# A change to a kernel

A Trainium2 kernel in raw Bass. Each change is traced through the code before it is run; then its result is given, and at the end why.

## The inputs

The reference program's inputs, by name, type and shape:

~~~text
x: float32 [128, 64, 128]
ctx_1024: float32 [128, 64, 128]
mask_BxSxS2_bf0: bool [128, 64, 64]
L0_attn_Wq: float32 [128, 128]
L0_attn_bq: float32 [128]
L0_attn_Wk: float32 [128, 128]
L0_attn_bk: float32 [128]
L0_attn_Wv: float32 [128, 128]
L0_attn_bv: float32 [128]
L0_attn_Wo: float32 [128, 128]
L0_attn_bo: float32 [128]
L0_xattn_Wq: float32 [128, 128]
L0_xattn_Wk: float32 [128, 128]
L0_xattn_Wv: float32 [128, 128]
L0_xattn_Wo: float32 [128, 128]
L0_ffn_W1: float32 [8, 512, 128]
L0_ffn_W2: float32 [8, 128, 512]
L0_ffn_Wr: float32 [8, 128]
~~~

## The kernel

This version passes the check below. Parts that the changes do not touch are left out, as marked.

~~~python
import numpy as np
import concourse.bass as bass
from concourse import mybir
from contextlib import ExitStack
F32, F16, BF16, U8, U32, I32 = (mybir.dt.float32, mybir.dt.float16, mybir.dt.bfloat16, mybir.dt.uint8, mybir.dt.uint32, mybir.dt.int32)
ACT = mybir.ActivationFunctionType
ALU = mybir.AluOpType
AX = mybir.AxisListType
B, S, D = 128, 64, 128
TOK = B * S
P = 128
NT = TOK // P
GT = 4
GTOK = GT * P
G = NT // GT
GB = GTOK // S
HB = GB // 2
E, DFF, FC = 8, 512, 4
# ... lines 19 to 22 left out
BIG = float(2.0 ** 100)
PAIRS = [(a, b) for a in range(E) for b in range(a + 1, E)]
# ... lines 25 to 29 left out
PT = 2 * GT
NPAIR = G // 2
# ... lines 32 to 35 left out
class Layer:
    def __init__(self, name, heads, cross, w):
        self.name, self.cross = name, cross
        self.dk = D // heads
        self.quads = heads // 4
        self.nh = self.quads * 2
# ... lines 42 to 44 left out
        self.last_classes = list(self.class_slots.values())[-1]
# ... lines 46 to 49 left out
SELF = Layer("self", 8, False, (0, 1, 2, 3))
CROSS = Layer("cross", 16, True, (4, 5, 6, 7))
# ... lines 52 to 61 left out
def units(layer):
    return [(u // 2, u % 2) for u in range(layer.nh)]
def program(nc, x, ctx_in, mask, wstack, biases, w12, wr, const, out):
    ctx = ExitStack()
    with ctx:
# ... lines 67 to 70 left out
        X = sb("X", [P, NT, D], F32)
        ident = sb("ident", [P, P], F32)
# ... lines 73 to 87 left out
        negI = sb("negI", [P, P], BF16)
# ... lines 89 to 104 left out
        vz = {}
        for la in (SELF, CROSS):
            vz[la.name] = [sb(f"vz_{la.name}{i}", [P, 2, GT * la.quads, 2, 2, la.dk + 1], F32) for i in range(2)]
# ... lines 108 to 130 left out
        vz_flat = [v[:].rearrange("p a n b c e -> p (a n b c e)") for v in vz["self"]]
# ... lines 132 to 136 left out
        left, same = (bfull[:, n * PT * E:(n + 1) * PT * E].rearrange("p (t e) -> p t e", e=E) for n in range(2))
        best, first, next_best, second, lesser, both, key = (Wf[:].rearrange("p w d -> p (w d)")[:, 11 * NT + PT * n:11 * NT + PT * (n + 1)] for n in range(7))
        LG = Wf[:].rearrange("p w d -> p (w d)")[:, 10 * NT:10 * NT + PT * E].rearrange("p (t e) -> p t e", e=E)
        tab = bfull[:, 2 * PT * E:2 * PT * E + (2 * NC + 5) * NP].rearrange("p (n c) -> p n c", c=NP)
        gap, turned, ranks, odds, share, gate0, gate1, shift, base = (
# ... lines 142 to 151 left out
        Xw = X[:].rearrange("p t d -> p (t d)")
# ... lines 153 to 161 left out
        kz = {la.name: [[home[:, (m + n) * 4 * GTOK:(m + n + 1) * 4 * GTOK].rearrange("p (b c s) -> p b c s", b=GB, c=4) for n in range(2)]
                        for m in (0, 2)] for la, home in ((SELF, XTa[:]), (CROSS, wst[:].bitcast(F16)))}
# ... lines 164 to 180 left out
        pool_ready, prep, wh_done, w_scaled, w_high, w_low, w_split = (
            sem(n) for n in "pool_ready prep wh_done w_scaled w_high w_low w_split".split())
# ... lines 183 to 186 left out
        NAMES = ("xs xt xh xl ct ch cl q qh ql k kh klo kl kz v vh s mx inj ex t ph pv rc nm at ah al o zz st mv rs fin").split()
        sems = {la.name: {n: sem(f"{la.name}_{n}") for n in NAMES} for la in (SELF, CROSS)}
        r_xt, r_xh, r_xl, r_lg, r_hr, r_lr, r_pick, r_m, r_s, r_rank, r_r, r_prod, r_keep, r_ex, r_pos, r_lot, r_word, r_tab, r_id, r_count, cleared = (sem(n) for n in (
            "r_xt r_xh r_xl r_lg r_hr r_lr r_pick r_m r_s r_rank r_r r_prod r_keep r_ex r_pos r_lot r_word r_tab r_id r_count cleared".split()))
# ... lines 191 to 216 left out
        def tiles_of_pair(p):
            return bass.ds(p * PT, PT)
# ... lines 219 to 223 left out
        def table_of(g):
            return CHUNKS.index(g - 2) - 1 if isinstance(g, int) and g > 2 and g - 2 in CHUNKS else None
        def halves(la, pair, width):
            start = 4 * 512 + pair % 2 * 512 if la.cross else 5 * 512 - HB * width
# ... lines 228 to 230 left out
        def vdst(la, i, b2_, jp):
            return vz[la.name][i][S * jp:S * jp + S, b2_, :, jp, :, 0:la.dk]
        @block.sync
        def _(sp):
            sp.dma_start(ident[:], const[:, 0:P]).then_inc(ld_w, 16)
            sp.dma_start(X[:, 0:GT, :], x_v[0]).then_inc(ld_x[0], 16)
# ... lines 237 to 241 left out
            sp.dma_start(X[:, GT:2 * GT, :], x_v[1]).then_inc(ld_x[1], 16)
            with sp.Fori(1, G // 2) as j:
                for i in range(2):
                    wait_apart(sp, ld_x[i], 16 * j, ld_x[i], 16)
                    sp.dma_start(X[:, bass.ds((2 * j + i) * GT, GT), :], x_v[bass.ds(2 * j + i, 1)].rearrange("o p t d -> p (o t) d")).then_inc(ld_x[i], 16)
            for i in range(2):
                sp.dma_start(piece[i], w12[:, i * PIECE:(i + 1) * PIECE]).then_inc(ld_piece[i], 16)
            sp.wait_ge(pool_ready, POOL_READY)
# ... lines 250 to 258 left out
            sc = sems["cross"]
# ... lines 260 to 289 left out
            load_rows(0, 0)
            for k in range(2, 4):
                load(k, k)
            load_rows(1, 1)
            for i in range(2):
                load_places(i, i)
            turn(0, 0)
            with sp.Fori(0, (NJ - 3) // 2) as j:
                turn(2 * j + 1, 1)
                turn(2 * j + 2, 0)
            again(NJ - 2, 1)
        @block.gpsimd
        def _(pool):
# ... lines 303 to 316 stand in the diff
                        for par in range(2):
                            nc.gpsimd.memset(v[S * jp:S * jp + S, par, :, jp, :, la.dk:la.dk + 1], WS).then_inc(pool_ready, 1)
            def stage(g, i, done, transposed):
                if not isinstance(g, int) or g >= 2:
                    wait_apart(pool, transposed, g - 1, pool_ready, POOL_READY)
                nc.gpsimd.tensor_copy(xs[i][:], X[:, bass.ds(g * GT, GT), :]).then_inc(done, 1)
            def inv_std(g, stats_done, before, done):
                wait_apart(pool, stats_done, g + 1, pool_ready, POOL_READY)
                nc.gpsimd.tensor_scalar(ve[:], mv[:, :, 1], EPS, None, ALU.add).then_inc(var_eps, 1)
                pool.wait_ge(var_eps, before + g + 1)
                nc.gpsimd.tensor_tensor(rstd[:], ve[:], mhalf[:], ALU.pow).then_inc(done, 1)
            def convert(g, i):
                wait_apart(pool, ld_m[i], 16 * (g - i) + 32, pool_ready, POOL_READY)
                if not isinstance(g, int) or g >= 2:
                    wait_apart(pool, sems["cross"]["s"], (g - 1) * CROSS.nh, pool_ready, POOL_READY)
                nc.gpsimd.tensor_copy(mbf[i][:], mraw[i][:]).then_inc(mask_done, 1)
            def split(g, i):
                high, low = (whl.rearrange("p (c h d) -> p c h d", h=2, d=P)[:, :, n, :] for n in range(2))
                src = piece[i].rearrange("p (c d) -> p c d", d=P)
                wait_apart(pool, ld_piece[i], 8 * (g - i) + 16, pool_ready, POOL_READY)
                nc.gpsimd.tensor_scalar(src, src, WS, None, ALU.mult).then_inc(w_scaled, 1)
                wait_apart(pool, w_scaled, g + 1, pool_ready, POOL_READY)
                nc.gpsimd.tensor_copy(high, src).then_inc(w_high, 1)
                wait_apart(pool, w_high, g + 1, pool_ready, POOL_READY)
                nc.gpsimd.tensor_tensor(low, src, high, ALU.subtract).then_inc(w_low, 1)
                wait_apart(pool, w_low, g + 1, pool_ready, POOL_READY)
                nc.gpsimd.tensor_copy(W12[:, bass.ds(g * 2 * PIECE, 2 * PIECE)], whl).then_inc(w_split, 1)
            def low_rows(h):
                wait_apart(pool, r_hr, h + 1, pool_ready, POOL_READY)
                nc.gpsimd.tensor_tensor(xhl[:, tiles_of(h), D:2 * D], X[:, tiles_of(h), :], xhl[:, tiles_of(h), 0:D], ALU.subtract).then_inc(r_lr, 1)
            def running(p):
                wait_apart(pool, r_m, p + 1, pool_ready, POOL_READY)
                for t in range(PT):
                    tile = M16[:, tiles_of_pair(p), :][:, t, :]
                    if t:
                        wait_apart(pool, r_s, PT * p + t, pool_ready, POOL_READY)
                        nc.gpsimd.tensor_tensor(S16[:, t, :], S16[:, t - 1, :], tile, ALU.add).then_inc(r_s, 1)
                    elif first_group(p):
                        nc.gpsimd.tensor_copy(S16[:, 0, :], tile).then_inc(r_s, 1)
                    else:
                        wait_apart(pool, r_rank, p, pool_ready, POOL_READY)
                        nc.gpsimd.tensor_tensor(S16[:, 0, :], S16[:, PT - 1, :], tile, ALU.add).then_inc(r_s, 1)
# ... lines 359 to 370 left out
            def attention(la, before, next_opening):
                s = sems[la.name]
                def ahead(g, i):
                    if not la.cross:
                        wait_apart(pool, ld_x[i], 8 * (g - i) + 16, pool_ready, POOL_READY)
                    stage(g, i, s["xs"], s["xt"])
                def opening():
                    if la.cross:
                        pool.wait_ge(sems["self"]["xt"], G)
                        pool.wait_ge(sems["self"]["fin"], 2)
# ... lines 381 to 384 left out
                def body(g, i, follow, p):
                    route = la.cross and not (isinstance(g, int) and g < 2)
                    if la.cross and isinstance(g, int) and g >= first_tables:
                        late_body(g, i, follow, p)
                        return
                    if route:
                        low_rows(g - 2)
                    if follow >= 2:
                        ahead(g + 2, i)
                    if not la.cross and follow == 0:
                        next_opening()
                    if not first_group(g):
                        inv_std(g - 1, s["mv"], before, s["rs"])
                    if la.cross and follow >= 2:
                        convert(g + 2, i)
                    if route and i == 1:
# ... lines 401 to 403 left out
                def late_body(g, i, follow, p):
                    for u in range(la.nh):
                        pool.wait_ge(s["t"], g * la.nh + u + 1)
                        if u == slot(la, "HIGH"):
                            low_rows(g - 2)
                        if u == slot(la, "HIGH") + 1 and follow >= 2:
                            ahead(g + 2, i)
                        if u == slot(la, "O") + 2:
                            inv_std(g - 1, s["mv"], before, s["rs"])
                            if follow >= 2:
# ... lines 414 to 417 left out
                def groups():
# ... lines 419 to 422 left out
                    inv_std(G - 1, s["mv"], before, s["rs"])
                return opening, groups
            pool.wait_ge(pool_ready, POOL_READY)
            next_opening, next_groups = attention(CROSS, G, None)
            _, groups = attention(SELF, 0, next_opening)
            groups()
            pool.wait_ge(sems["self"]["fin"], G)
# ... lines 430 to 434 left out
            def take(j, i):
                wait_apart(pool, ld_r[i], 8 * (j - i) + 16, pool_ready, POOL_READY)
                nc.gpsimd.tensor_tensor(xa[i], row16[i][:, :, 0:D], row16[i][:, :, D:2 * D], ALU.add).then_inc(f_xs, 1)
            def give(j, i, more):
                inv_std(j, f_mv, 2 * G, f_rs)
                wait_apart(pool, f_rs, j + 1, pool_ready, POOL_READY)
                nc.gpsimd.tensor_tensor(nmr[:], mneg[:], rstd[:], ALU.mult).then_inc(f_nm, 1)
                wait_apart(pool, ld_i[i], 8 * (j - i) + 16, pool_ready, POOL_READY)
                for k in range(4):
                    if k == 2 and more:
                        take(j + 2, i)
                    if k % 2 == 0:
                        wait_apart(pool, f_fin, 2 * j + k // 2 + 2, pool_ready, POOL_READY)
# ... lines 448 to 462 left out
        def _(pe):
# ... lines 464 to 468 left out
            def attention(la):
                s = sems[la.name]
                us = units(la)
                W = 4 * (la.dk + 1)
                def XT(g, i):
# ... lines 474 to 477 left out
                    for t in range(GT):
                        m = nc.tensor.transpose(M0[:, t * P:(t + 1) * P], xs[i][:, t, :], ident[:])
                    m.then_inc(s["xt"], 1)
                def CT(g, i):
# ... lines 482 to 484 left out
                    for t in range(GT):
                        m = nc.tensor.transpose(M1[:, t * P:(t + 1) * P], cin[i][:, t, :], ident[:])
                    m.then_inc(s["ct"], 1)
                def proj(out_, w, r, bias, done):
                    m = three(out_, (Wh[:, w, :], Wl[:, w, :]), r, stop=bias is None)
                    if bias is not None:
                        m = nc.tensor.matmul(out_, b2[:, bias * D:(bias + 1) * D], ones2[:], start=False, stop=True)
                    m.then_inc(done, 1)
                def Qp(g, i):
                    pe.wait_ge(s["xl"], g + 1)
# ... lines 495 to 511 left out
                def scores(g, u, i):
                    n = g * la.nh + u
# ... lines 514 to 532 left out
                def less_max(g, u):
                    pe.wait_ge(s["mx"], g * la.nh + u + 1)
                    nc.tensor.matmul(SC[u % 2][:].rearrange("p (r k) -> p r k", k=S), negI[:],
                                     mx[u % 2][:].unsqueeze(2).to_broadcast([P, 8, S]),
                                     start=False, stop=True, skip_group_check=True).then_inc(s["inj"], 1)
                def flip(g, u, i):
                    n = g * la.nh + u
                    pe.wait_ge(s["ex"], n + 1)
                    wait(pe, s["ph"], n - 1)
                    for b in range(HB):
                        m = nc.tensor.transpose(TB[u % 2][:, b * P:(b + 1) * P], pr[u % 2][:, b * P:(b + 1) * P], ident[:])
                    m.then_inc(s["t"], 1)
                def values(g, u, i, early=None):
                    n = g * la.nh + u
                    quad, half = us[u]
                    pe.wait_ge(s["ph"], n + 1)
                    if u % 2 == 0:
                        wait(pe, s["nm"], g * (la.nh // 2) + u // 2 - (1 if la.cross else 0))
                    dst = halves(la, u // 2, W)[:, u % 2 * HB * W:]
                    if early:
                        early()
                    if u == 0:
                        pe.wait_ge(s["vh"], g + 1)
                    for b in range(HB):
                        bb = half * HB + b
                        c = slice(b * P, (b + 1) * P)
                        v = vz[la.name][i][:, bb % 2, (bb // 2) * la.quads + quad].rearrange("p j c d -> p (j c d)")
                        m = nc.tensor.matmul(dst[:, b * W:(b + 1) * W], pt[u % 2][:, c], v, start=True, stop=True)
                    m.then_inc(s["pv"], 1)
                def AT(g, i):
                    pe.wait_ge(s["nm"], (g + 1) * (la.nh // 2))
                    pe.wait_ge(s["klo"], min(g + 3, G) if isinstance(g, int) else g + 3)
                    for t in range(GT):
                        m = nc.tensor.transpose(M1[:, t * P:(t + 1) * P], at[i][:, t, :], ident[:])
# ... lines 567 to 575 left out
                def RT(h, vh):
                    pe.wait_ge(s["fin"], h + 1)
                    pe.wait_ge(s["vh"], vh)
                    wait(pe, r_xl, h)
                    if isinstance(h, int):
                        for t in range(GT):
                            m = nc.tensor.transpose(M0[:, t * P:(t + 1) * P], X[:, h * GT + t, :], ident[:])
# ... lines 583 to 597 left out
                def rank(p, dst):
                    pe.wait_ge(r_s, PT * (p + 1))
                    flat = dst[:, 0:PT * NP]
                    nc.tensor.matmul(flat, tri[:], M16[:, tiles_of_pair(p), :].rearrange("p t c -> p (t c)"), start=True, stop=False, skip_group_check=True)
                    m = nc.tensor.matmul(flat, ones2[:, 0:P], S16.rearrange("p t c -> p (t c)"), start=False, stop=True, skip_group_check=True)
                    m.then_inc(r_rank, 1)
                def body(g, i, follow, p):
                    first = first_group(g)
                    route = la.cross and not (isinstance(g, int) and g < 2)
                    ranked = la.cross and i == 0 and not (isinstance(g, int) and g < 4)
                    for u in range(la.nh):
                        flip(g, u, i)
                        if ranked and u == slot(la, "RANK"):
                            values(g, u - 1, i, lambda: rank(p - 2, lead[0]))
                        elif route and u == slot(la, "LG"):
                            def narrow():
                                if table_of(g) is not None:
                                    count(lead[1][:, GT * E:])
                                logits(g - 2, lead[1])
                            values(g, u - 1, i, narrow)
                        elif u > 0:
                            values(g, u - 1, i)
                        elif not first:
                            values(g - 1, la.nh - 1, 1 - i)
                        if u + 1 < la.nh:
                            less_max(g, u + 1)
                        elif follow:
                            less_max(g + 1, 0)
                        if u + 2 < la.nh:
                            scores(g, u + 2, i)
                        elif follow:
                            scores(g + 1, u + 2 - la.nh, 1 - i)
                        if follow:
                            if u == slot(la, "QK"):
                                Qp(g + 1, 1 - i)
                                Kp(g + 1, 1 - i)
                            if u == slot(la, "V"):
                                Vp(g + 1, 1 - i)
                        if u == slot(la, "AT") and not first:
                            AT(g - 1, 1 - i)
                        if u == slot(la, "O") and not first:
                            O(g - 1, 1 - i)
                        if route and u == slot(la, "RT"):
                            RT(g - 2, g + 2 if not isinstance(g, int) else min(g + 2, G))
                        if follow >= 2:
                            if u == slot(la, "XT"):
                                XT(g + 2, i)
                            if la.cross and u == slot(la, "CT"):
                                CT(g + 2, i)
                def opening(last_values, last_out):
                    XT(0, 0)
                    pe.wait_ge(prep, PREP if la.cross else FIRST)
                    if la.cross:
                        pe.wait_ge(sems["self"]["zz"], G - 1)
# ... lines 652 to 660 left out
                    if la.cross:
                        pe.wait_ge(sems["self"]["zz"], G)
# ... lines 663 to 666 left out
                def last_values():
                    values(G - 1, la.nh - 1, 1)
# ... lines 669 to 671 left out
                def closing():
# ... lines 673 to 675 left out
                    pe.wait_ge(r_s, PT * (NPAIR - 1))
                    count(last_rk[0][:, PT * NP:])
                    rank(NPAIR - 2, last_rk[0])
# ... lines 679 to 682 left out
                    pe.wait_ge(r_s, PT * NPAIR)
                    count(last_rk[1][:, PT * NP:])
                    rank(NPAIR - 1, last_rk[1])
                return opening, lambda: over_groups(la, pe, body), closing if la.cross else (last_values, last_out)
            pe.wait_ge(ld_w, 96)
            pe.wait_ge(pool_ready, 2)
            opening, groups, last = attention(SELF)
            opening(None, None)
            groups()
            opening, groups, closing = attention(CROSS)
            opening(*last)
# ... lines 694 to 738 left out
            def turn(j, half, word, last):
                base = offsets(word, 0)
                for k in range(4):
                    i, q, follow = 4 * j + k, 4 * half + k, not (last and k == 3)
                    if k == 3 and follow:
                        word = carried()
                    if follow:
# ... lines 746 to 750 left out
                    if k == 1 and not last:
# ... lines 752 to 758 left out
            first = offsets(word, 0)
            for e in range(2):
                up(0, e, first)
# ... lines 762 to 768 left out
        def _(act):
            act.wait_ge(ld_w, 96)
            nc.scalar.activation(Wh[:], Wf[:], ACT.Copy, scale=WS).then_inc(wh_done, 1)
            def attention(la):
                s = sems[la.name]
# ... lines 774 to 785 left out
                def classes(g, i, part):
                    act.wait_ge(s["qh"], g + 1)
                    act.wait_ge(s["kh"], g + 1)
                    for c in part:
                        src, dst, c = (qh, qzh[i], c) if c < 4 else (kh, kz[la.name][0][i], c - 4)
                        k = la.masks + c + (0 if src is qh else 4)
                        m = nc.scalar.activation(dst[:, :, c, :], src[:].rearrange("p (b s) -> p b s", b=GB), ACT.Copy,
                                                 scale=cst[:, k:k + 1])
                    if part == la.last_classes:
# ... lines 795 to 801 left out
                def ex(g, u):
                    act.wait_ge(s["inj"], g * la.nh + u + 1)
                    nc.scalar.activation(pr[u % 2][:], SC[u % 2][:], ACT.Exp).then_inc(s["ex"], 1)
                def ph(g, u):
                    act.wait_ge(s["t"], g * la.nh + u + 1)
                    nc.scalar.activation(pt[u % 2][:], TB[u % 2][:], ACT.Copy).then_inc(s["ph"], 1)
                def ah(g):
                    act.wait_ge(s["at"], g + 1)
                    nc.scalar.activation(ath[:], M1[:], ACT.Copy).then_inc(s["ah"], 1)
                def high_rows(h):
                    act.wait_ge(s["fin"], h + 1)
                    nc.scalar.activation(xhl[:, tiles_of(h), 0:D], X[:, tiles_of(h), :], ACT.Copy).then_inc(r_hr, 1)
                def rh(h):
                    act.wait_ge(r_xt, h + 1)
                    wait(act, r_lg, h)
                    nc.scalar.activation(rth, M0[:], ACT.Copy).then_inc(r_xh, 1)
                def odds_of(c):
                    act.wait_ge(r_m, CHUNKS[c + 1] // 2)
                    nc.scalar.activation(odds[:, chunk(c)], gap[:, chunk(c)], ACT.Exp, scale=IWS).then_inc(r_ex, 1)
# ... lines 821 to 833 stand in the diff
                        if u == slot(la, "AT") and not first_group(g):
                            ah(g - 1)
                        if route and u == slot(la, "HIGH"):
                            high_rows(g - 2)
                        if route and u == slot(la, "RT"):
                            rh(g - 2)
                        if follow >= 2:
                            if u == slot(la, "XT"):
                                xh(g + 2, i)
                            if la.cross and u == slot(la, "CT"):
                                ch(g + 2, i)
                        if follow and u in la.class_slots:
                            classes(g + 1, 1 - i, la.class_slots[u])
                        if follow and u == slot(la, "VH"):
                            vh(g + 1, 1 - i)
                def opening(last_out):
                    first_part, *parts_left = la.class_slots.values()
# ... lines 851 to 859 left out
                    for part in parts_left:
                        classes(0, 0, part)
                    if not la.cross:
                        act.wait_ge(pool_ready, POOL_READY)
# ... lines 864 to 870 left out
                def closing():
# ... lines 872 to 874 left out
                    odds_of(NC - 2)
                    rh(G - 1)
                    high_rows(G - 1)
                    odds_of(NC - 1)
                return opening, lambda: over_groups(la, act, body), closing if la.cross else last_out
            opening, groups, last_out = attention(SELF)
            opening(None)
            groups()
            opening, groups, closing = attention(CROSS)
# ... lines 884 to 886 left out
            def out_fin(j, half, pair):
                if pair == 0:
                    act.wait_ge(f_nm, j + 1)
                for k in (2 * pair, 2 * pair + 1):
# ... lines 891 to 914 left out
        @block.vector
        def _(dve):
            links = [0]
            def link(ins):
                links[0] += 1
                ins.then_inc(prep, 1)
                dve.wait_ge(prep, links[0])
            dve.wait_ge(ld_w, 96)
            dve.wait_ge(pool_ready, 1)
            link(nc.vector.tensor_scalar(bh[:], bf, WS, None, ALU.mult))
            link(nc.vector.scalar_tensor_tensor(out=bl, in0=bf, scalar=WS, in1=bh[:], op0=ALU.mult, op1=ALU.subtract))
            link(nc.vector.tensor_scalar(bf, bl, ident[0:2, 1:2], None, ALU.mult))
# ... lines 927 to 933 stand in the diff
                link(nc.vector.scalar_tensor_tensor(out=Wrl[:], in0=Wrf[:], scalar=WS, in1=Wrh[:], op0=ALU.mult, op1=ALU.subtract))
                link(nc.vector.tensor_scalar(bigI[:], ident[:], -BIG, None, ALU.mult))
                link(nc.vector.tensor_copy(ident16[:], ident[:]))
                link(nc.vector.tensor_copy(tri[:], cst[:, 24:24 + P]))
                link(nc.vector.tensor_copy(place[:, 0:NJ], cst[:, NX - NJ:NX]))
                assert links[0] == PREP
                nc.vector.memset(ones_c, 1.0).then_inc(r_r, 1)
            def attention(la):
                s = sems[la.name]
                us = units(la)
                W = 4 * (la.dk + 1)
                def low(dst, psum, high, scale, done):
                    nc.vector.scalar_tensor_tensor(out=dst, in0=psum, scalar=scale, in1=high, op0=ALU.mult, op1=ALU.subtract).then_inc(done, 1)
                def xl(g, i):
                    dve.wait_ge(s["xh"], g + 1)
                    nc.vector.tensor_tensor(xtl[i][:], M0[:], xth[i][:], ALU.subtract).then_inc(s["xl"], 1)
                def cl(g, i):
                    dve.wait_ge(s["ch"], g + 1)
                    nc.vector.tensor_tensor(ctl[i][:], M1[:], cth[i][:], ALU.subtract).then_inc(s["cl"], 1)
# ... lines 953 to 957 left out
                def classes(g, i, part):
                    dve.wait_ge(s["ql"], g + 1)
                    dve.wait_ge(s["klo"], g + 1)
                    for c in part:
                        src, dst, c = (ql, qzl[i], c) if c < 4 else (kl, kz[la.name][1][i], c - 4)
                        k = la.masks + c + (0 if src is ql else 4)
                        m = nc.vector.tensor_scalar(dst[:, :, c, :], src[:].rearrange("p (b s) -> p b s", b=GB),
                                                    cst[:, k:k + 1], None, ALU.mult)
                    if part == la.last_classes:
                        m.then_inc(s["kl"], 1)
                def top(g, u):
                    n = g * la.nh + u
                    dve.wait_ge(s["s"], n + 1)
                    nc.vector.tensor_reduce(mx[u % 2][:], SC[u % 2][:].rearrange("p (r k) -> p r k", k=S), AX.X, ALU.max).then_inc(s["mx"], 1)
                def norm(g, u, i):
                    quad, half = us[u]
                    many = 2 * HB
                    dve.wait_ge(s["pv"], g * la.nh + u + 1)
                    n = g * (la.nh // 2) + u // 2
# ... lines 977 to 982 left out
                    for c in range(2):
                        for b2_ in range(2):
# ... lines 985 to 988 left out
                            m = nc.vector.tensor_tensor(dst, src, r, ALU.mult)
                    m.then_inc(s["nm"], 1)
                def al(g):
                    dve.wait_ge(s["ah"], g + 1)
                    nc.vector.tensor_tensor(atl[:], M1[:], ath[:], ALU.subtract).then_inc(s["al"], 1)
                def xg(g):
                    return X[:, bass.ds(g * GT, GT), :]
                def stats(g):
                    dve.wait_ge(s["o"], g + 1)
                    nc.vector.scalar_tensor_tensor(out=z[:], in0=M1[:].rearrange("p (t d) -> p t d", t=GT), scalar=IWS, in1=xg(g),
                                                   op0=ALU.mult, op1=ALU.add).then_inc(s["zz"], 1)
                    dve.wait_ge(s["zz"], g + 1)
                    layer_stats(s["st"], s["mv"], g)
                def finish(g):
                    layer_norm(s["rs"], g, xg(g), s["fin"])
                def rl(h):
                    dve.wait_ge(r_xh, h + 1)
                    nc.vector.tensor_tensor(rtl, M0[:], rth, ALU.subtract).then_inc(r_xl, 1)
                def body(g, i, follow, p):
                    first = first_group(g)
                    route = la.cross and not (isinstance(g, int) and g < 2)
                    ranked = la.cross and i == 0 and not (isinstance(g, int) and g < 4)
                    c_now = table_of(g) if la.cross else None
                    tables = c_now is not None
                    for u in range(la.nh):
                        if u == slot(la, "O") + 1 and not first:
                            stats(g - 1)
                        if ranked and u == slot(la, "RANK") + 1:
                            dve.wait_ge(s["pv"], g * la.nh + u)
                            of_class(p - 2, lead[0])
                        if route and u == slot(la, "LG") + 1:
                            dve.wait_ge(s["pv"], g * la.nh + u)
                            if tables:
                                whole(c_now, lead[1][:, GT * E:])
                            keep(g - 2, i, p - 1, lead[1])
                        if u % 2 == 0:
                            if u > 0:
                                norm(g, u - 1, i)
                            elif not first:
                                norm(g - 1, la.nh - 1, 1 - i)
                        if u + 2 < la.nh:
                            top(g, u + 2)
                        elif follow:
                            top(g + 1, u + 2 - la.nh)
                        if follow:
                            if u == slot(la, "QK"):
# ... lines 1035 to 1041 stand in the diff
                        if ranked and u == slot(la, "RANK") + 1:
                            own_rank(p - 2)
                        if tables and u == slot(la, "LG") + 1:
                            capacity(c_now)
                            place_rows(c_now, 0)
                        if tables and u == slot(la, "LG") + 2 and parts(c_now) > 1:
                            place_rows(c_now, 1)
                        if route and u == slot(la, "RT"):
                            rl(g - 2)
                        if follow >= 2:
                            if u == slot(la, "XT"):
                                xl(g + 2, i)
                            if la.cross and u == slot(la, "CT"):
# ... lines 1055 to 1078 stand in the diff
                        cl(1, 1)
                    top(0, 0)
                    top(0, 1)
# ... lines 1082 to 1088 stand in the diff
                    last["al"]()
                    of_class(NPAIR - 2, last_rk[0])
                    whole(NC - 2, last_rk[0][:, PT * NP:])
                    own_rank(NPAIR - 2)
                    after_rows(NC - 2)
                    last["stats"]()
                    gates_of(NC - 2)
                    last["finish"]()
                    keep(G - 2, 0, NPAIR - 1, last_lg[0])
                    capacity(NC - 2)
                    rl(G - 1)
# ... lines 1100 to 1106 stand in the diff
                    whole(NC - 1, last_rk[1][:, PT * NP:])
                    own_rank(NPAIR - 1)
                    capacity(NC - 1)
                    place_rows(NC - 1, 0)
                    words()
                return opening, lambda: over_groups(la, dve, body), closing if la.cross else last
            def layer_stats(st_sem, mv_sem, g):
                for t in range(GT):
                    m = nc.vector.bn_stats(st[:, t, :], z[:, t, :])
                m.then_inc(st_sem, 1)
                wait_apart(dve, st_sem, g + 1, prep, PREP)
                for t in range(GT):
                    m = nc.vector.bn_aggr(mv[:, t, :], st[:, t, :])
                m.then_inc(mv_sem, 1)
            def layer_norm(rs_sem, g, dst, done):
                dve.wait_ge(rs_sem, g + 1)
                for t in range(GT):
                    m = nc.vector.tensor_scalar(dst[:, t, :], z[:, t, :], mv[:, t, 0:1], rstd[:, t:t + 1], ALU.subtract, ALU.mult)
                m.then_inc(done, 1)
            low_index = cst[:, 16:24].unsqueeze(1).to_broadcast([P, PT, E])
            o = 24 + P
            code, steps = cst[:, o:o + NP], cst[:, o + NP:o + (NC + 1) * NP]
            lane_rows = cst[:, o + (NC + 1) * NP:o + (NC + 1) * NP + 1]
            room, start, more, shifted, ones_c = (tab[:, n] for n in range(5))
            ends = [tab[:, 5 + c] for c in range(NC)]
            past = tab[:, 5 + NC]
# ... lines 1133 to 1140 stand in the diff
                        ins.then_inc(r_m, 1)
# ... lines 1142 to 1156 stand in the diff
                then(nc.vector.tensor_tensor(turned[:, tiles_of_pair(p)], first, second, ALU.is_gt))
                then(nc.vector.tensor_tensor(lesser, first, second, ALU.min))
                then(nc.vector.tensor_tensor(both, first, second, ALU.add))
                then(nc.vector.scalar_tensor_tensor(out=key, in0=lesser, scalar=float(E - 1), in1=both, op0=ALU.mult, op1=ALU.add))
                then(nc.vector.tensor_tensor(M16[:, tiles_of_pair(p), :], key.unsqueeze(2).to_broadcast([P, PT, NP]),
                                             code.unsqueeze(1).to_broadcast([P, PT, NP]), ALU.is_equal), True)
                assert steps_done[0] == PICKS + 1
            def running_on(p):
                dve.wait_ge(r_m, p + 1)
                dve.wait_ge(r_rank, p)
                for t in range(PT):
                    if t:
                        dve.wait_ge(r_s, PT * p + t)
                    nc.vector.tensor_tensor(S16[:, t, :], S16[:, (t - 1) % PT, :], M16[:, PT * p + t, :], ALU.add).then_inc(r_s, 1)
            def keep(h, i, p, src):
                dve.wait_ge(r_lg, h + 1)
                wait(dve, r_m, p)
                nc.vector.tensor_copy(LG[:, i * GT:(i + 1) * GT, :], by_expert(src)).then_inc(r_keep, 1)
            def of_class(p, src):
                dve.wait_ge(r_rank, p + 1)
                dve.wait_ge(r_r, p + 1)
                nc.vector.tensor_tensor(product, M16[:, tiles_of_pair(p), :], by_class(src), ALU.mult).then_inc(r_prod, 1)
            def whole(c, src):
                dve.wait_ge(r_count, c + 1)
                link(nc.vector.tensor_scalar(blocks, totals(src), float(P - 1), None, ALU.add))
            def own_rank(p):
                dve.wait_ge(r_prod, p + 1)
                nc.vector.tensor_reduce(ranks[:, tiles_of_pair(p)], product, AX.X, ALU.add).then_inc(r_r, 1)
            def gates_of(c):
# ... lines 1186 to 1188 left out
                link(nc.vector.tensor_scalar(q, o, 1.0, WS, ALU.add, ALU.mult))
                link(nc.vector.reciprocal(q, q))
                link(nc.vector.scalar_tensor_tensor(out=w, in0=o, scalar=1.0, in1=turned[:, ts], op0=ALU.subtract, op1=ALU.mult))
                link(nc.vector.scalar_tensor_tensor(out=gates[:, ts, 0], in0=w, scalar=1.0, in1=q, op0=ALU.add, op1=ALU.mult))
                link(nc.vector.tensor_tensor(w, o, w, ALU.subtract))
                link(nc.vector.tensor_tensor(gates[:, ts, 1], w, q, ALU.mult))
            def capacity(c):
                link(nc.vector.tensor_scalar(blocks, blocks, 7, None, ALU.arith_shift_right))
                if c == 0:
                    link(nc.vector.tensor_scalar(room, blocks, float(P), None, ALU.mult))
                    link(nc.vector.tensor_tensor_scan(ends[0], ones_c, room, 0.0, ALU.mult, ALU.add))
                    link(nc.vector.tensor_tensor(start, ends[0], room, ALU.subtract))
                else:
                    link(nc.vector.tensor_scalar(shifted, blocks, float(P), None, ALU.mult))
                    link(nc.vector.tensor_tensor(more, shifted, room, ALU.subtract))
                    link(nc.vector.tensor_tensor_scan(past, ones_c, more, 0.0, ALU.mult, ALU.add))
                    link(nc.vector.tensor_scalar(ends[c], past, ends[c - 1][:, NP - 1:NP], None, ALU.add))
                    link(nc.vector.tensor_tensor(more, ends[c], shifted, ALU.subtract))
                    link(nc.vector.tensor_tensor(more, more, start, ALU.subtract))
            def after_rows(c):
# ... lines 1209 to 1211 left out
                link(nc.vector.tensor_tensor(past, past, more, ALU.mult))
                link(nc.vector.tensor_tensor(start, start, past, ALU.add))
                link(nc.vector.tensor_copy(room, shifted))
            def place_rows(c, part):
                n = (chunk(c).stop - chunk(c).start) // parts(c)
                ts = slice(chunk(c).start + part * n, chunk(c).start + (part + 1) * n)
# ... lines 1218 to 1220 left out
                if c == 0:
                    link(nc.vector.tensor_tensor(f, M16[:, ts, :], wide(start), ALU.mult))
                else:
                    link(nc.vector.tensor_tensor(f, ranks[:, ts].unsqueeze(2).to_broadcast([P, n, NP]), wide(room), ALU.is_ge))
                    link(nc.vector.tensor_tensor(f, f, wide(more), ALU.mult))
                    link(nc.vector.tensor_tensor(f, f, wide(start), ALU.add))
                    link(nc.vector.tensor_tensor(f, f, M16[:, ts, :], ALU.mult))
                link(nc.vector.tensor_reduce(base[:, ts], f, AX.X, ALU.add))
                nc.vector.tensor_tensor(pos[:, ts], base[:, ts], ranks[:, ts], ALU.add).then_inc(r_pos, 1)
            def words():
                link(nc.vector.tensor_scalar(past_all, ends_all, lane_rows, None, ALU.is_le))
                link(nc.vector.tensor_tensor(past_all, past_all, steps, ALU.mult))
                link(nc.vector.tensor_reduce(best[:, 0:1], past_all, AX.X, ALU.add))
                nc.vector.tensor_scalar(lot[:, 0:1], best[:, 0:1], 1.0, None, ALU.add).then_inc(r_lot, 1)
                dve.wait_ge(r_word, 1)
                nc.vector.tensor_copy(tabw[0:1, :], bank[0][0:1, 0:NJ]).then_inc(r_tab, 1)
            opening, groups, last = attention(SELF)
# ... lines 1238 to 1240 left out
            opening, groups, closing = attention(CROSS)
            opening(last)
            groups()
            closing()
            def low(i, q):
                dve.wait_ge(f_s, i + 1)
                nc.vector.tensor_tensor(sl[q % 2][:], s32[q % 2], sh[q % 2][:], ALU.subtract).then_inc(f_sl, 1)
            def mix(i, q, e):
# ... lines 1249 to 1252 left out
                z4, add = zr[q // 4][:, q % 4, :], (zr if e else xa)[q // 4][:, q % 4, :]
                nc.vector.scalar_tensor_tensor(out=z4, in0=bank[4 + q % 4][:, e * P:(e + 1) * P], scalar=row_gate[q // 4][:, q % 4, e:e + 1],
                                               in1=add, op0=ALU.mult, op1=ALU.add).then_inc(f_z if e else f_a, 1)
# ... lines 1256 to 1258 left out
            def moments(j):
# ... lines 1260 to 1266 left out
                nc.vector.tensor_scalar(mneg[:], mv[:, :, 0], -1.0, None, ALU.mult).then_inc(f_mv, 1)
# ... lines 1268 to 1280 left out
                    if k > 1 or not start:
                        spread(i - 2, (q + 6) % 8)
                    if k > 0 or not start:
                        mix(i - 1, (q + 7) % 8, 1)
                    if k == 1 and not start:
                        moments(j - 1)
            turn(0, 0)
            with dve.Fori(0, (NJ - 1) // 2) as j:
                turn(2 * j + 1, 1)
                turn(2 * j + 2, 0)
            mix(NTILE - 1, 3, 0)
            spread(NTILE - 2, 2)
            mix(NTILE - 1, 3, 1)
# ... lines 1294 to 1300 stand in the diff
               14: (1, 1, 1, 1, 1, 1, 0, 1), 15: (1, 1, 1, 1, 1, 1, 1, 1), 16: (3, 4, 16)}
SENDS, sent_rows = {}, 0
for group, counts in SEND_COUNTS.items():
    SENDS[group] = [range(sent_rows + sum(counts[:n]), sent_rows + sum(counts[:n + 1])) for n in range(len(counts))]
    sent_rows += sum(counts)
SLOTS = {"self": {"QK": 0, "V": 1, "AT": 1, "O": 2, "XT": 3, "FIN": 3, "VH": 2},
         "cross": {"QK": 0, "V": 2, "AT": 3, "O": 4, "XT": 5, "CT": 6, "FIN": 7, "HIGH": 1, "RT": 3, "RANK": 3, "LG": 5, "VH": 2}}
def slot(la, what):
    return SLOTS[la.name][what]
def kernel(x, ctx_1024, mask_BxSxS2_bf0, L0_attn_Wq, L0_attn_bq, L0_attn_Wk, L0_attn_bk, L0_attn_Wv, L0_attn_bv, L0_attn_Wo,
           L0_attn_bo, L0_xattn_Wq, L0_xattn_Wk, L0_xattn_Wv, L0_xattn_Wo, L0_ffn_W1, L0_ffn_W2, L0_ffn_Wr):
    import concourse.bacc as bacc
    from concourse.bass_utils import run_bass_kernel_spmd
# ... lines 1314 to 1316 left out
    wstack = np.stack([np.asarray(w) for w in (
        L0_attn_Wq, L0_attn_Wk, L0_attn_Wv, by_head_pair(L0_attn_Wo, SELF),
        np.asarray(L0_xattn_Wq).T, np.asarray(L0_xattn_Wk).T, np.asarray(L0_xattn_Wv).T, by_head_pair(np.asarray(L0_xattn_Wo).T, CROSS))])
# ... lines 1320 to 1322 left out
    for la in (SELF, CROSS):
        head = np.arange(P) // la.dk
        quad, pair, second = head // 4, head % 4 // 2, head % 2
        for c in range(4):
            const[:, P + la.masks + c] = 2 * (quad // 2) + second == c
            const[:, P + la.masks + 4 + c] = 2 * (quad % 2) + pair == c
# ... lines 1329 to 1331 left out
    first, second = (np.array([pair[n] for pair in PAIRS]) for n in range(2))
    rows = E * first + second
    const[:, o:o + NP] = rows - 9 * E
    steps = [np.append(np.diff(rows), last) for last in [rows[0] - rows[-1]] * (NC - 1) + [0]]
# ... lines 1336 to 1354 left out
~~~

## The check

Each version is built for the chip and then run in the instruction-level simulator with its race detector on. The run must end, and the outputs must be finite and agree with the reference within bounds. A version can fail by a data race, a semaphore race, a deadlock, NaN or inf, wrong values, a read of memory that it has not written, or a refusal by the build. The simulator fills memory that was never written with NaN and refuses most reads of bytes that still belong to an earlier tile.

## Change 1, to the kernel above

~~~diff
--- before.py
+++ after.py
@@ -303,14 +303,15 @@
             nc.gpsimd.memset(b2[:], 0.0).then_inc(pool_ready, 1)
             nc.gpsimd.memset(ones2[:], 1.0).then_inc(pool_ready, 1)
             nc.gpsimd.memset(mhalf[:], -0.5).then_inc(pool_ready, 1)
-            for i in range(2):
+            for i, la in enumerate((SELF, CROSS)):
+                for v in vz[la.name]:
+                    nc.gpsimd.memset(v[:].rearrange("p a b c d e -> p (a b c d e)"), 0.0).then_inc(pool_ready, 1)
                 pool.wait_ge(ld_x[i], 16)
                 nc.gpsimd.tensor_copy(xs[i][:], X[:, i * GT:(i + 1) * GT, :]).then_inc(sems["self"]["xs"], 1)
+            pool.wait_ge(sems["self"]["xl"], 1)
             nc.gpsimd.memset(blank[:, 0:D + 2], 0).then_inc(pool_ready, 1)
             nc.gpsimd.memset(blank[:, D + 2:RW], TOK).then_inc(pool_ready, 1)
-            zeroed = [nc.gpsimd.memset(v[:].rearrange("p a b c d e -> p (a b c d e)"), 0.0).then_inc(pool_ready, 1)
-                      for pair in vz.values() for v in pair]
-            pool.wait_ge(pool_ready, 5 + len(zeroed))
+            pool.wait_ge(pool_ready, 9)
             for la in (SELF, CROSS):
                 for v in vz[la.name]:
                     for jp in range(2):
@@ -821,13 +822,13 @@
                 def body(g, i, follow, p):
                     route = la.cross and not (isinstance(g, int) and g < 2)
                     for u in range(la.nh):
-                        if la.cross and u == 0 and table_of(g) is not None:
-                            odds_of(table_of(g))
                         ph(g, u)
                         if u + 1 < la.nh:
                             ex(g, u + 1)
                         elif follow:
                             ex(g + 1, 0)
+                        if la.cross and u == 0 and table_of(g) is not None:
+                            odds_of(table_of(g))
                         if follow:
                             if u == slot(la, "QK"):
                                 qkh(g + 1, 1 - i)
@@ -927,7 +928,6 @@
             link(nc.vector.scalar_tensor_tensor(out=b2[0:2, :], in0=bh[:], scalar=ident[0:2, 0:1], in1=bf, op0=ALU.mult, op1=ALU.add))
             dve.wait_ge(wh_done, 1)
             link(nc.vector.scalar_tensor_tensor(out=Wl[:], in0=Wf[:], scalar=WS, in1=Wh[:], op0=ALU.mult, op1=ALU.subtract))
-            link(nc.vector.tensor_scalar(negI[:], ident[:], -1.0, None, ALU.mult))
             assert links[0] == FIRST
             def prepare_cross():
                 link(nc.vector.tensor_scalar(Wrh[:], Wrf[:], WS, None, ALU.mult))
@@ -1035,7 +1035,7 @@
                                 qkl(g + 1, 1 - i)
                         if u == slot(la, "AT") and not first:
                             al(g - 1)
-                        if tables and u == 1:
+                        if tables and u == 2:
                             if c_now:
                                 after_rows(c_now)
                             gates_of(c_now)
@@ -1055,24 +1055,28 @@
                                 cl(g + 2, i)
                         if follow and u in la.class_slots:
                             classes(g + 1, 1 - i, la.class_slots[u])
-                        if u == slot(la, "FIN") and not first:
+                        if u == slot(la, "FIN") and not first and (la.cross or follow):
                             finish(g - 1)
-                    if route and i == 1:
-                        select(p - 1)
+                        if route and i == 1 and u >= la.nh - 2:
+                            select(p - 1, u - la.nh + 2)
                 def opening(last):
                     first_part, *parts_left = la.class_slots.values()
                     xl(0, 0)
                     if la.cross:
                         cl(0, 0)
                         last["norm"]()
+                    else:
+                        link(nc.vector.tensor_scalar(negI[:], ident[:], -1.0, None, ALU.mult))
                     qkl(0, 0)
                     classes(0, 0, first_part)
                     if la.cross:
                         last["al"]()
+                        last["finish before"]()
                         dve.wait_ge(w_split, G)
                     for n, part in enumerate(parts_left):
                         classes(0, 0, part)
                         if la.cross and n == 0:
+                            dve.wait_ge(sems["self"]["fin"], G - 1)
                             last["stats"]()
                     xl(1, 1)
                     if la.cross:
@@ -1082,7 +1086,8 @@
                     if la.cross:
                         last["finish"]()
                 last = {"norm": lambda: norm(G - 1, la.nh - 1, 1), "al": lambda: al(G - 1),
-                        "stats": lambda: stats(G - 1), "finish": lambda: finish(G - 1)}
+                        "stats": lambda: stats(G - 1), "finish": lambda: finish(G - 1),
+                        "finish before": lambda: finish(G - 2)}
                 def closing():
                     last["norm"]()
                     rl(G - 2)
@@ -1100,7 +1105,8 @@
                     place_rows(NC - 2, 0)
                     after_rows(NC - 1)
                     keep(G - 1, 1, NPAIR - 1, last_lg[1])
-                    select(NPAIR - 1)
+                    select(NPAIR - 1, 0)
+                    select(NPAIR - 1, 1)
                     running_on(NPAIR - 1)
                     gates_of(NC - 1)
                     of_class(NPAIR - 1, last_rk[1])
@@ -1133,8 +1139,8 @@
             ends_all, past_all = (tab[:, n:n + NC].rearrange("p n c -> p (n c)") for n in (5, 5 + NC))
             def each(v):
                 return v.unsqueeze(2).to_broadcast([P, PT, E])
-            def select(p):
-                steps_done = [0]
+            def select(p, part):
+                steps_done = [8 * part]
                 def then(ins, last=False):
                     steps_done[0] += 1
                     if last:
@@ -1142,15 +1148,18 @@
                     else:
                         ins.then_inc(r_pick, 1)
                         dve.wait_ge(r_pick, PICKS * p + steps_done[0])
-                dve.wait_ge(r_keep, 2 * p + 2)
-                then(nc.vector.tensor_reduce(best, LG, AX.X, ALU.max))
-                then(nc.vector.tensor_tensor(same, LG, each(best), ALU.is_equal))
-                then(nc.vector.tensor_tensor(same, same, low_index, ALU.mult))
-                then(nc.vector.tensor_reduce(first, same, AX.X, ALU.min))
-                then(nc.vector.tensor_tensor(same, low_index, each(first), ALU.is_equal))
-                then(nc.vector.scalar_tensor_tensor(out=left, in0=same, scalar=-BIG, in1=LG, op0=ALU.mult, op1=ALU.add))
-                then(nc.vector.tensor_reduce(next_best, left, AX.X, ALU.max))
-                then(nc.vector.tensor_tensor(gap[:, tiles_of_pair(p)], next_best, best, ALU.subtract))
+                if part == 0:
+                    dve.wait_ge(r_keep, 2 * p + 2)
+                    then(nc.vector.tensor_reduce(best, LG, AX.X, ALU.max))
+                    then(nc.vector.tensor_tensor(same, LG, each(best), ALU.is_equal))
+                    then(nc.vector.tensor_tensor(same, same, low_index, ALU.mult))
+                    then(nc.vector.tensor_reduce(first, same, AX.X, ALU.min))
+                    then(nc.vector.tensor_tensor(same, low_index, each(first), ALU.is_equal))
+                    then(nc.vector.scalar_tensor_tensor(out=left, in0=same, scalar=-BIG, in1=LG, op0=ALU.mult, op1=ALU.add))
+                    then(nc.vector.tensor_reduce(next_best, left, AX.X, ALU.max))
+                    then(nc.vector.tensor_tensor(gap[:, tiles_of_pair(p)], next_best, best, ALU.subtract))
+                    assert steps_done[0] == 8
+                    return
                 then(nc.vector.tensor_tensor(same, left, each(next_best), ALU.is_equal))
                 then(nc.vector.tensor_tensor(same, same, low_index, ALU.mult))
                 then(nc.vector.tensor_reduce(second, same, AX.X, ALU.min))
@@ -1294,7 +1303,7 @@
             spread(NTILE - 1, 3)
             moments(NJ - 1)
 POOL_READY = 5 + 4 * 4 + 4
-FIRST = 6
+FIRST = 5
 PREP = 12
 PICKS = 15
 SEND_COUNTS = {10: (0, 0, 0, 0, 0, 0, 0, 2), 11: (1, 1, 1, 1, 1, 1, 1, 1), 12: (1, 1, 1, 1, 1, 1, 1, 1), 13: (1, 1, 1, 1, 1, 1, 1, 1),
~~~

### Trace

1. The diff, in order.
 - Pool setup: the four `vz` memsets move in front of the two `xs` copies, two per copy; a wait `sems["self"]["xl"]` >= 1 is added before the `blank` memsets; the count wait becomes 9.
 - ACT body: `odds_of` moves from before `ph(g, 0)` to after `ex(g, 1)`.
 - DVE: the link writing `negI` moves from the preparation into the self opening; `FIRST` goes from 6 to 5.
 - DVE body: `after_rows`/`gates_of` move from u 1 to u 2.
 - DVE: the self layer's `finish(G-2)` leaves the last body for the cross opening as `"finish before"`, with a wait on `fin` before `stats(G-1)`.
 - DVE: `select` is split into parts 0 and 1, at u = 6 and 7 of odd cross groups, and called twice in `closing`.

2. Pool counts. `b2`, `ones2` and `mhalf` give 3, four `vz` memsets give 7, two `blank` memsets give 9. `pool.wait_ge(pool_ready, 9)` therefore stands for all nine. The WS memsets are 2 layers x 2 buffers x 2 `jp` x 2 `par` = 16, total 25, and `POOL_READY = 5 + 4 * 4 + 4` = 25. The WS memsets overwrite zeroed bytes only after the wait. DVE's wait for 1 still means `b2` and PE's wait for 2 still means `ones2`, because those memsets stay first in the one queue, which the Trainium skill on PSUM calls strict FIFO for GpSimd. All increments come from Pool.

3. Does the new wait on `xl` close a cycle? `xl(0, 0)` on DVE waits for `xh` >= 1, ACT's `xh` follows PE's `XT(0, 0)`, which needs `xs[0]`. Pool issues both `xs` copies before the wait, so even `XT(1, 1)` has its input. DVE needs `ld_w`, `pool_ready` 1 and `wh_done` to get there; ACT gives `wh_done` after `ld_w` alone. ACT's `act.wait_ge(pool_ready, POOL_READY)` stands late in its opening, after the class work. That class work waits for `qh`, and Q waits for `xl`, so `xl(0, 0)` is already past. SP issues all X loads and the first two pieces before its own `POOL_READY` wait. No cycle appears. The first lines of ACT's opening are left out, but the class work printed after them depends on `xl`.

4. Readers of `vz`: PE's `values` waits for `vh`, whose ACT writer comes after `POOL_READY` in the opening. The memset order inside the setup does not matter to them. `blank` is declared in left-out lines; SP's wait for `POOL_READY` still covers its memsets.

5. `FIRST`. The links before the assert are `bh`, `bl`, `bf`, `b2`, `Wl`: 5, equal to `FIRST`. PE waits for `prep` >= 5, so `Wl` and `b2` are complete.

6. Who orders `negI` before PE reads it? The wait of PE no longer covers it. `less_max(0, 0)` waits for `s["mx"]` >= 1, which comes from `top(0, 0)`. DVE issues `top(0, 0)` later in the same opening, after `link` has executed `dve.wait_ge(prep, 6)`. Thus completion of `negI` precedes the issue of `top`, and `mx` carries the order to PE. The read is ordered, and `ident` was loaded under `ld_w`. Some of the `scores` lines are left out; the printed reader of `negI` is `less_max`.

7. `assert links[0] == PREP`. `prepare_cross` has `Wrh`, `Wrl`, `bigI`, `ident16`, `tri`, `place`: 6. With `negI` linked first, 5 + 1 + 6 = 12. This requires the self opening to run before `prepare_cross()`. The calls fall in the left-out lines around 1238 to 1240. If the order were the other way the assert would see 11 and stop the build. `FIRST` as PE's separate threshold fits an opening that comes first, but the lines themselves are not printed.

8. The deferred `finish(G-2)`. With G = 16 the last self body (g = 15, `follow` 0) does `stats(14)` at u = 3 and now skips `finish(14)`. Bodies 1 to 14 have `follow` nonzero and do `finish(0)` to `finish(13)`, so `fin` is 14. The cross opening then runs `norm`, `qkl`, classes, `al`, `finish(14)`, giving `fin` = 15 = G - 1. `stats(15)` would overwrite `z`, `st` and `mv`, which `finish(14)` reads; `dve.wait_ge(sems["self"]["fin"], G - 1)` holds it until that read is complete.

9. Pool's `rstd`. `inv_std(15)` waits for `mv` >= 16, which follows `stats(15)`, which follows the wait on `fin` 15. So `rstd` is not rewritten while `finish(14)` reads it. `finish(14)` itself waits for `rs` >= 15, from `inv_std(14)` in Pool's last body, after `next_opening()`. The printed waits there are `xt` >= 16 and `fin` >= 2, both met early. Nothing printed needs `fin` 15 sooner: PE's cross opening uses `zz` >= 15, given by `stats(14)` in the last body. Pool's `fin` >= G wait stands after its `inv_std(15)`. Group 14 of X is read again only after that wait. The dictionary passed to the cross opening is the self layer's `last`, so the new key exists and closes over the self semaphores.

10. `select` split. Cross has 16 heads: 4 quads, `nh` = 8, so u = 6 is part 0 and u = 7 part 1. At g = 3, p = 1: `keep(1, 1, 0)` runs at u = 6 (`LG` + 1) before the select at the end of that trip, so `r_keep` reaches 2 and `2 * 0 + 2` holds. At g = 15, p = 7: `select(6)` needs 14; `keep(13)` makes it 14. `closing` covers pair 7 after `keep(G - 1)`.

11. `r_pick`. Part 0 waits for 15p + 1 to 15p + 8, part 1 starts from 8 and goes to 15p + 15, and the sixteenth step raises `r_m`; `PICKS + 1` = 16 agrees. Part 1's first read of `left` and `next_best` follows the waited eighth step.

12. What runs on DVE between the parts? In an odd group at u = 7: `top`, `finish` and possibly classes. The `tab` and chunk work (`capacity`, `place_rows`, `gates_of`) and the `ranked` work belong to even groups, since chunks follow whole pairs. None writes `best`, `first`, `left` or `same` between. The next `keep` into LG waits for `r_m`.

13. `odds_of` and `gates_of`. At an even g the odds need `r_m` >= (g - 2) / 2, delivered by DVE in group g - 1. `ex(g, 1)` before it waits for `inj`, which needs `top(g, 1)`, also from group g - 1. So ACT is not stuck. `gates_of` at u = 2 stands after `norm(g, 1)`, whose `pv` depends on `ph(g, 1)`; ACT reaches that without help from DVE's gates. Its first three lines are left out; moving it later relative to the odds does not tighten their order. `place_rows`, from u = 6, and the `RANK` work, at u = 4, remain after it, and so do `whole` and `capacity`.

14. Weighing. No printed line yields a fault. The riskiest new access is PE's read of `negI` with `FIRST` reduced; `link`'s wait before `top(0, 0)` and `less_max`'s wait on `mx` close it. The second is `z` and `rstd` under the deferred finish, closed by the `fin` wait. The remaining doubt is the unseen place of `prepare_cross()`. The forecast is that it passes.

Verdict before the run: it passes the check (chance of passing: 87 in 100).

### Result

The version passed the check.

## Why change 1 passed

A near version failed with a data race:

~~~text
RaceCondition: Single-core race (core 0)
WRITE(z) without proper synchronization with prior op READ(z) which is DVE instruction #597, but this WRITE is only synchronized with DVE instructions through #596.
Prior Instruction I-10811 : DVE TensorScalarPtr wait:S[self_rs]>=15 out=[dt.float32@X_set+7168:[[8192, 128], [1, 128]]] in=[dt.float32@z_set:[[512, 128], [1, 128]], dt.float32@mv_set:[[8, 128], [1, 1]], dt.float32@rstd_set:[[4, 128], [1, 1]]] op0=AluOpType.subtract reverse0=False op1=AluOpType.mult reverse1=False apply_transpose=False is_tensor_scalar_addr=False is_scalar_tensor_tensor=False is_tensor_tensor_scan=False negate_second_output=False 
[cut]
~~~

From that version to this one:

~~~diff
--- before.py
+++ after.py
@@ -1077,4 +1077,5 @@
                         classes(0, 0, part)
                         if la.cross and n == 0:
+                            dve.wait_ge(sems["self"]["fin"], G - 1)
                             last["stats"]()
                     xl(1, 1)
~~~

The easiest break is the deferred `finish(G - 2)`. Its `layer_norm` reads `z`, `mv` and `rstd`; `stats(G - 1)` then overwrites `z`, and `mv` through `layer_stats`.

In the kernel before the change, `finish(14)` stood in the last self body, ahead of `al(15)`. `stats` waits for `s["o"]` >= 16; the output projection likely waits for `al` (those PE lines are left out), so that wait also covered `finish(14)`. The change puts `last["finish before"]()` after `last["al"]()`, outside that chain.

The near version shows this. Its prior read waits for `S[self_rs]>=15` and writes `X_set+7168`, which is 14 x 512: `finish(14)`, t = 0. It is DVE instruction #597, while the write of `z` is synchronized only through #596, likely `al(15)`. `dve.wait_ge(sems["self"]["fin"], G - 1)` supplies the order: `finish(0)` to `finish(14)` bring `fin` to 15, the last increment coming from t = 3.

The deciding rule, that queue order on DVE does not by itself order an overwrite after a read, comes from the message. The Trainium skill on VectorE measures stale reads after writes on one engine, not this write after a read; the chip's behaviour here is not run.

The trace in hindsight. The forecast was right. Step 8 decided it, naming the `fin` wait that the near version lacks. One false detail stands there: "`z`, `st` and `mv`, which `finish(14)` reads"; `layer_norm` reads `z`, `mv` and `rstd`, and `st` only feeds `bn_aggr`. Step 14 ranks `negI` above `z`, while the near run broke on `z`; the closure given for `z` is still the right one.

Step 7 rested on the unseen place of `prepare_cross()`; the pass settles that its count reaches 12. Step 12 inferred even chunk groups from `CHUNKS`, whose values are left out, and step 13 leaned on unseen lines of `gates_of`; the run found no fault there. The counts 9, 25, 5, 12, 15 and 14 recount correctly.

To carry over. When an operation that reads a shared buffer is moved past the step that carried its order to the next writer, check whether the writer's remaining waits still cover that read, same engine included, and count the semaphore that must replace them.
